# Moving the bottom-MLP work into the final embedding tables, with the matching waits at the hand-over to the interaction phase

A Trainium2 kernel in raw Bass, reviewed for correctness before it was run.

## The reference

~~~python
import numpy as np
import jax
import jax.numpy as jnp
def _softmax(x, axis=-1):
    return jax.nn.softmax(x, axis=axis)
def _gelu(x):
    return jax.nn.gelu(x, approximate=True)
def _silu(x):
    return jax.nn.silu(x)
def _sigmoid(x):
    return jax.nn.sigmoid(x)
def _layernorm(x, axis=-1, eps=1e-05):
    m = jnp.mean(x, axis=axis, keepdims=True)
    v = jnp.var(x, axis=axis, keepdims=True)
    return (x - m) / jnp.sqrt(v + eps)
def _scatter_add(tgt, idx, src, axis=0):
    return tgt.at[idx].add(src)
def _segment_sum(src, seg, n):
    return jax.ops.segment_sum(src, seg, n)
kernel_name = 'mk_rec_standalone_d1_rec_r8_165e10'
def setup_inputs(seed: int=0):
    np.random.seed(seed)
    _w = jnp.asarray
    def _rec_inputs():
        import jax
        import jax.numpy as jnp
        _rk = jax.random.key(seed)
        r_dense_x = -0.00338568 + 1.0005 * jax.random.normal(jax.random.fold_in(_rk, 1), (2048, 13), jnp.float32)
        r_sparse_off = jax.random.randint(jax.random.fold_in(_rk, 2), (26, 2048), 0, 2048, jnp.int32)
        return (r_dense_x, r_sparse_off)
    r_dense_x, r_sparse_off = _rec_inputs()
    def _L0_rec_setup():
        import jax, jax.numpy as jnp
        import numpy as np
        NUM_SPARSE = 26
        EMB_ROWS = 12500
        D = 64
        B = 2048
        NUM_DENSE = 13
        NUM_FEA = NUM_SPARSE + 1
        def _emb_bag_sum(table, idx, off):
            seg = jnp.searchsorted(off, jnp.arange(idx.shape[0]), side='right') - 1
            return jax.ops.segment_sum(table[idx], seg, num_segments=off.shape[0])
        def _forward(dense_x, sparse_off, sparse_idx, emb_tables, W_bot0, b_bot0, W_bot1, b_bot1, W_bot2, b_bot2, W_top0, b_top0, W_top1, b_top1, W_top2, b_top2):
            x = jax.nn.relu(dense_x @ W_bot0 + b_bot0)
            x = jax.nn.relu(x @ W_bot1 + b_bot1)
            x = jax.nn.relu(x @ W_bot2 + b_bot2)
            pooled = jax.vmap(_emb_bag_sum)(emb_tables, sparse_idx, sparse_off)
            T = jnp.concatenate([x[:, None, :], jnp.transpose(pooled, (1, 0, 2))], axis=1)
            Z = jnp.einsum('bik,bjk->bij', T, T)
            li, lj = np.triu_indices(NUM_FEA, k=1)
            z = jnp.concatenate([x, Z[:, li, lj]], axis=1)
            y = jax.nn.relu(z @ W_top0 + b_top0)
            y = jax.nn.relu(y @ W_top1 + b_top1)
            y = y @ W_top2 + b_top2
            return jax.nn.sigmoid(y[:, 0])
        key = jax.random.key(seed)
        ks = jax.random.split(key, 12)
        inp = {}
        inp['dense_x'] = jax.random.normal(ks[0], (B, NUM_DENSE), dtype=jnp.float32)
        inp['sparse_off'] = jnp.tile(jnp.arange(B, dtype=jnp.int64)[None, :], (NUM_SPARSE, 1))
        inp['sparse_idx'] = jax.random.randint(ks[1], (NUM_SPARSE, B), 0, EMB_ROWS, dtype=jnp.int64)
        inp['emb_tables'] = jax.random.uniform(ks[2], (NUM_SPARSE, EMB_ROWS, D), dtype=jnp.float32, minval=-0.01, maxval=0.01)
        def lin(k, fan_in, fan_out):
            lim = (6.0 / (fan_in + fan_out)) ** 0.5
            return jax.random.uniform(k, (fan_in, fan_out), dtype=jnp.float32, minval=-lim, maxval=lim)
        inp['W_bot0'] = lin(ks[3], NUM_DENSE, 512)
        inp['b_bot0'] = jnp.zeros((512,), jnp.float32)
        inp['W_bot1'] = lin(ks[4], 512, 256)
        inp['b_bot1'] = jnp.zeros((256,), jnp.float32)
        inp['W_bot2'] = lin(ks[5], 256, D)
        inp['b_bot2'] = jnp.zeros((D,), jnp.float32)
        inter = NUM_FEA * (NUM_FEA - 1) // 2 + D
        inp['W_top0'] = lin(ks[6], inter, 512)
        inp['b_top0'] = jnp.zeros((512,), jnp.float32)
        inp['W_top1'] = lin(ks[7], 512, 256)
        inp['b_top1'] = jnp.zeros((256,), jnp.float32)
        inp['W_top2'] = lin(ks[8], 256, 1)
        inp['b_top2'] = jnp.zeros((1,), jnp.float32)
        return inp
    _L0_rec_all = _L0_rec_setup()
    _L0_rec_in = {k: v for k, v in _L0_rec_all.items() if k in ('sparse_idx', 'emb_tables', 'W_bot0', 'b_bot0', 'W_bot1', 'b_bot1', 'W_bot2', 'b_bot2', 'W_top0', 'b_top0', 'W_top1', 'b_top1', 'W_top2', 'b_top2')}
    del _L0_rec_all
    return {'r_dense_x': r_dense_x, 'r_sparse_off': r_sparse_off, 'L0_rec_sparse_idx': _L0_rec_in['sparse_idx'], 'L0_rec_emb_tables': _L0_rec_in['emb_tables'], 'L0_rec_W_bot0': _L0_rec_in['W_bot0'], 'L0_rec_b_bot0': _L0_rec_in['b_bot0'], 'L0_rec_W_bot1': _L0_rec_in['W_bot1'], 'L0_rec_b_bot1': _L0_rec_in['b_bot1'], 'L0_rec_W_bot2': _L0_rec_in['W_bot2'], 'L0_rec_b_bot2': _L0_rec_in['b_bot2'], 'L0_rec_W_top0': _L0_rec_in['W_top0'], 'L0_rec_b_top0': _L0_rec_in['b_top0'], 'L0_rec_W_top1': _L0_rec_in['W_top1'], 'L0_rec_b_top1': _L0_rec_in['b_top1'], 'L0_rec_W_top2': _L0_rec_in['W_top2'], 'L0_rec_b_top2': _L0_rec_in['b_top2']}
def reference(r_dense_x, r_sparse_off, L0_rec_sparse_idx, L0_rec_emb_tables, L0_rec_W_bot0, L0_rec_b_bot0, L0_rec_W_bot1, L0_rec_b_bot1, L0_rec_W_bot2, L0_rec_b_bot2, L0_rec_W_top0, L0_rec_b_top0, L0_rec_W_top1, L0_rec_b_top1, L0_rec_W_top2, L0_rec_b_top2):
    import jax
    import jax.numpy as jnp
    def _L0_rec_ref(dense_x, sparse_off, sparse_idx, emb_tables, W_bot0, b_bot0, W_bot1, b_bot1, W_bot2, b_bot2, W_top0, b_top0, W_top1, b_top1, W_top2, b_top2):
        import jax, jax.numpy as jnp
        import numpy as np
        NUM_SPARSE = 26
        EMB_ROWS = 12500
        D = 64
        B = 2048
        NUM_DENSE = 13
        NUM_FEA = NUM_SPARSE + 1
        def _emb_bag_sum(table, idx, off):
            seg = jnp.searchsorted(off, jnp.arange(idx.shape[0]), side='right') - 1
            return jax.ops.segment_sum(table[idx], seg, num_segments=off.shape[0])
        def _forward(dense_x, sparse_off, sparse_idx, emb_tables, W_bot0, b_bot0, W_bot1, b_bot1, W_bot2, b_bot2, W_top0, b_top0, W_top1, b_top1, W_top2, b_top2):
            x = jax.nn.relu(dense_x @ W_bot0 + b_bot0)
            x = jax.nn.relu(x @ W_bot1 + b_bot1)
            x = jax.nn.relu(x @ W_bot2 + b_bot2)
            pooled = jax.vmap(_emb_bag_sum)(emb_tables, sparse_idx, sparse_off)
            T = jnp.concatenate([x[:, None, :], jnp.transpose(pooled, (1, 0, 2))], axis=1)
            Z = jnp.einsum('bik,bjk->bij', T, T)
            li, lj = np.triu_indices(NUM_FEA, k=1)
            z = jnp.concatenate([x, Z[:, li, lj]], axis=1)
            y = jax.nn.relu(z @ W_top0 + b_top0)
            y = jax.nn.relu(y @ W_top1 + b_top1)
            y = y @ W_top2 + b_top2
            return jax.nn.sigmoid(y[:, 0])
        return _forward(dense_x, sparse_off, sparse_idx, emb_tables, W_bot0, b_bot0, W_bot1, b_bot1, W_bot2, b_bot2, W_top0, b_top0, W_top1, b_top1, W_top2, b_top2)
    y = _L0_rec_ref(r_dense_x, r_sparse_off, L0_rec_sparse_idx, L0_rec_emb_tables, L0_rec_W_bot0, L0_rec_b_bot0, L0_rec_W_bot1, L0_rec_b_bot1, L0_rec_W_bot2, L0_rec_b_bot2, L0_rec_W_top0, L0_rec_b_top0, L0_rec_W_top1, L0_rec_b_top1, L0_rec_W_top2, L0_rec_b_top2)
    return y
_drawn_inputs = setup_inputs
def setup_inputs(seed=0):
    import zlib
    import numpy as np
    out = dict(_drawn_inputs(seed))
    spreads = {'L0_rec_b_bot0': (0.0, 0.8),
     'L0_rec_b_bot1': (0.0, 0.8),
     'L0_rec_b_bot2': (0.0, 2.0),
     'L0_rec_b_top0': (0.0, 0.467),
     'L0_rec_b_top1': (0.0, 0.8)}
    factors = {'r_dense_x': 6.814,
     'L0_rec_emb_tables': 8.0,
     'L0_rec_W_bot0': 6.688,
     'L0_rec_W_bot1': 5.025,
     'L0_rec_W_bot2': 5.611,
     'L0_rec_W_top2': 3.123}
    for name, (base, spread) in spreads.items():
        noise = np.random.default_rng([zlib.crc32(name.encode()), seed]).standard_normal(out[name].shape)
        drawn = base * np.exp(spread * noise) if base else spread * noise
        out[name] = jnp.asarray(drawn.astype(out[name].dtype))
    for name, factor in factors.items():
        out[name] = (out[name] * factor).astype(out[name].dtype)
    return out
~~~

## The kernel before

This version passed the check below.

~~~python
from contextlib import ExitStack
import concourse.bass as bass
from concourse import mybir
F32 = mybir.dt.float32
BF16 = mybir.dt.bfloat16
F16 = mybir.dt.float16
I32 = mybir.dt.int32
ALU = mybir.AluOpType
ACT = mybir.ActivationFunctionType
AX = mybir.AxisListType
P = 128
T = 26
FEA = T + 1
ROWS = 12500
D = 64
B = 2048
NB = B // P
HALF = B // 2
STEPS = 2 * NB - 1
DENSE, H0, H1 = 13, 512, 256
Y0, Y1 = 512, 256
CH = 256
NCH = B // CH
HCH = CH // 2
QUAD = 4
FPAD = 32
PAD = FPAD - FEA
NJ = (T - PAD + QUAD - 1) // QUAD
SUB = 4
UNITS = HCH // (SUB * QUAD)
GB = 2 * SUB * QUAD
BANK = 512
BEATS = 8
ROWS_LEFT = NB + NB // 2 - 1
LAG = NB - 2
def build(nc, off, idx, tables, xT, Wb0, bb0, Wb1, bb1, Wb2, bb2, Wt0, bt0, Wt1, bt1, Wt2, bt2, out):
    with ExitStack() as ctx:
        def sb(name, shape, dt=F32):
            return ctx.enter_context(nc.sbuf_tensor(name, shape, dt))
        def sem(name):
            return ctx.enter_context(nc.semaphore(name))
        featT = sb("featT", [P, FEA * HALF])
        wt0 = sb("wt0", [P, NJ, Y0])
        z = sb("z", [P, 2, NJ, 2, HCH])
        x_sb = sb("x_sb", [DENSE, B])
        still = sb("still", [P, 2, GB, FPAD])
        moving = sb("moving", [P, 2, GB // QUAD, 2, QUAD, T])
        NR = NB * D
        loop = sb("loop", [P, 2 * NR + 16 * P + NR])
        ge_lo = sb("ge_lo", [P, NB, P], BF16)
        eq_hi = sb("eq_hi", [P, NB, NB], BF16)
        lt_hi = sb("lt_hi", [P, NB, NB], BF16)
        lo_all = sb("lo_all", [P, (T + 1) * NB], F16)
        hi_all = sb("hi_all", [P, (T + 1) * NB], F16)
        lo_slot = sb("lo_slot", [P, NB])
        idx_all = sb("idx_all", [P, (T + 2) * NB], I32)
        idx_slot = sb("idx_slot", [P, 2, NB], I32)
        seg = sb("seg", [P, 2, NB])
        k_row = sb("k_row", [1, T * 32], I32)
        ident = sb("ident", [P, P])
        iota_l = sb("iota_l", [P, P], BF16)
        ones = sb("ones", [P, P], BF16)
        zeros = sb("zeros", [P, P], BF16)
        iota_h = sb("iota_h", [P, NB])
        bag_base = sb("bag_base", [P, NB])
        wt2 = sb("wt2", [P, Y1 // P])
        bias = sb("bias", [P, 16])
        cb0, cb1, cb2, ct0, ct1, ct2 = 0, 4, 6, 7, 11, 13
        def parts(tile, *widths):
            at, found = 0, []
            for w in widths:
                found.append(tile[:, at:at + w])
                at += w
            return found
        rows, member, pooled = parts(loop, 2 * NR, 16 * P, NR)
        rows = rows.rearrange("p (a r) -> p a r", a=2)
        member = member.rearrange("p (s b) -> p s b", b=P)
        top0, top1, wt1, y_out = parts(loop, Y0 // P * CH, Y1 // P * CH, Y0 // P * Y1, 2 * CH)
        top0 = top0.rearrange("p (m c) -> p m c", c=CH)
        top1 = top1.rearrange("p (m c) -> p m c", c=CH)
        wt1 = wt1.rearrange("p (k n) -> p k n", n=Y1)
        early = z[:, :, :, :, :].rearrange("p s n h b -> p (s n h b)")
        wb0, wb1, wb2, hid0 = parts(early, H0, H0 // P * H1, H1 // P * D, H0 // P * CH)
        hid1 = still[:, :, :, :].rearrange("p s b f -> p (s b f)")[:, 0:H1 // P * CH]
        wb1 = wb1.rearrange("p (k n) -> p k n", n=H1)
        wb2 = wb2.rearrange("p (k n) -> p k n", n=D)
        hid0 = hid0.rearrange("p (m c) -> p m c", c=CH)
        hid1 = hid1.rearrange("p (m c) -> p m c", c=CH)
        wb0 = wb0[0:DENSE, :]
        late = featT[:, (FEA - 8) * HALF:]
        TN = T * NB
        PW = STEPS + LAG
        (thr_raw, thr_i, lo_i, hi_i, idx_raw, idx_base, passed, block_end, k_of_step, k_int, off0, thr) = parts(
            late, B, TN, TN, TN, TN, TN, (NB - 1) * PW, NB, 32, 32, 1, B + 1)
        thr_raw, thr_i, lo_i, hi_i, idx_raw, idx_base, k_int = (
            x.bitcast(I32) for x in (thr_raw, thr_i, lo_i, hi_i, idx_raw, idx_base, k_int))
        thr_raw, passed, k_of_step, k_int, off0, thr = (x[0:T, :] for x in (thr_raw, passed, k_of_step, k_int, off0, thr))
        ps = ctx.enter_context(nc.psum_tensor("ps", [P, 8 * BANK], F32))
        def bank(n, k=1):
            return ps[:, n * BANK:(n + k) * BANK]
        COUNTS = bank(3)[:, 0:NB]
        ACC = (0, 4)
        off_in, idx_in, w_in, x_in = sem("off_in"), sem("idx_in"), sem("w_in"), sem("x_in")
        top_in = sem("top_in")
        consts_ready = sem("consts_ready")
        pool_step = sem("pool_step")
        dve_step = sem("dve_step")
        idx_ready = sem("idx_ready")
        thr_ready = sem("thr_ready")
        thr_turned = sem("thr_turned")
        digit_ready = sem("digit_ready")
        hot_ready = sem("hot_ready")
        counts_ready = sem("counts_ready")
        seg_ready = sem("seg_ready")
        kint_ready = sem("kint_ready")
        krow_in = sem("krow_in")
        slot_ready = sem("slot_ready")
        rows_in = [[sem(f"rows_in_{par}{h}") for h in "ab"] for par in ("even_", "odd_")]
        member_ready = sem("member_ready")
        member_used = sem("member_used")
        acc_read = sem("acc_read")
        turned = sem("turned")
        turned_read = sem("turned_read")
        mlp_made = sem("mlp_made")
        mlp_read = sem("mlp_read")
        zeros_ready = sem("zeros_ready")
        staged = sem("staged")
        gram_made = sem("gram_made")
        gram_act = sem("gram_act")
        gram_dve = sem("gram_dve")
        spare_act = sem("spare_act")
        spare_dve = sem("spare_dve")
        x_placed = sem("x_placed")
        top_made = sem("top_made")
        top_read = sem("top_read")
        out_done = [sem("out_done_a"), sem("out_done_b")]
        pool_held, dve_held, pe_held = sem("pool_held"), sem("dve_held"), sem("pe_held")
        block = ctx.enter_context(nc.Block())
        def stair_registers(engine_type, t):
            _, ks = nc.values_load_multi_w_load_instructions(
                k_row[0:1, bass.ds(t * 32, STEPS)], engines=(engine_type,), min_val=0, max_val=NB - 1,
                skip_runtime_bounds_check_because="k is a count of at most 15 blocks")
            return [nc.s_assert_within(k, max(0, s - NB + 1), min(NB - 1, s),
                                       skip_runtime_bounds_check_because="the staircase stays within the blocks")
                    for s, k in enumerate(ks)]
        def beat_steps(u):
            return range(4 * u, min(4 * u + 4, STEPS))
        def each_chunk(engine, do):
            do(0, 0, True, False)
            with engine.Fori(0, NCH // 2 - 1) as i:
                do(2 * i + 1, 1, False, False)
                do(2 * i + 2, 0, False, False)
            do(NCH - 1, 1, False, True)
        def copy_unit(eng, copy, cs, spare, done, c, slot, u):
            unit, par, col = UNITS * c + u, u % 2, u * SUB * QUAD
            eng.wait_ge(gram_made, unit + 5)
            banks = ps[:, (4 + 2 * par) * BANK:(6 + 2 * par) * BANK].rearrange("p (g h j) -> p h g j", h=2, g=SUB)
            def z_of(bag):
                return z[:, slot, :, :, col + bag:col + SUB * QUAD:QUAD].rearrange("p n h g -> p h g n")
            for bag in cs:
                last = copy(z_of(bag)[0:FPAD], banks[32 * bag:32 * bag + 32, :, :, bag * T:bag * T + NJ])
            last.then_inc(spare, 1)
            for m in (1, 2, 3, 0):
                if m == 0:
                    eng.wait_ge(spare, unit + 1)
                r = FPAD if m else FEA
                n = len(range(1 + PAD + m, FEA, QUAD))
                for bag in cs:
                    first = bag * T + PAD + m
                    last = copy(z_of(bag)[32 * m:32 * m + r, :, :, 0:n],
                                banks[32 * bag:32 * bag + r, :, :, first:first + (n - 1) * QUAD + 1:QUAD])
            last.then_inc(done, 1)
        def bags_of(at, rows_of, first, end):
            return featT[rows_of, first * HALF:end * HALF].rearrange("p (f b) -> p b f", b=HALF)[
                :, bass.ds(at, GB)]
        def stage_still(copy, at, slot, first, end):
            copy(still[:, slot, :, first:end], bags_of(at, slice(0, P), first, end))
            if first == 0:
                copy(still[:, slot, :, FEA:], bags_of(at, slice(0, P), 0, PAD))
        def stage_moving(copy, at, slot, half, first, end):
            first = max(first, 1)
            rows_of = slice(D * half, D * half + D)
            return copy(moving[rows_of, slot, :, half, :, first - 1:end - 1],
                        bags_of(at, rows_of, first, end).rearrange("p (g b) f -> p g b f", b=QUAD))
        def gram_unit(c, u):
            pe, unit = nc.tensor, UNITS * c + u
            if u % 2 == 0:
                pe.wait_ge(staged, UNITS // 2 * c + (u // 2 + 1))
            pe.wait_ge(gram_act, unit + 1)
            pe.wait_ge(gram_dve, unit + 1)
            slot = u // 2 % 2
            for g in range(SUB):
                group = SUB * (u % 2) + g
                at = (4 + 2 * (u % 2)) * BANK + 2 * P * g
                last = pe.matmul(ps[:, at:at + 2 * P].rearrange("p (h j) -> p h j", h=2)[:, :, 0:QUAD * T],
                                 still[:, slot, QUAD * group:QUAD * (group + 1)].rearrange("p b f -> p (b f)"),
                                 moving[:, slot, group].rearrange("p h b f -> p h (b f)"), start=True, stop=True)
            last.then_inc(gram_made, 1)
        MLP_FROM = T // 2 - 1 - NCH
        MLP_TILES = (0, 1, 2, 3), (4, 5, 6)
        @block.sync
        def _(sp):
            sp.dma_start(idx_raw, idx).then_inc(idx_in, 16)
            sp.dma_start(thr_raw, off).then_inc(off_in, 16)
            sp.dma_start(x_sb[:, :], xT).then_inc(x_in, 16)
            sp.dma_start(wb0, Wb0).then_inc(x_in, 16)
            sp.dma_start(wb1, Wb1.rearrange("(k p) n -> p k n", p=P)).then_inc(x_in, 16)
            sp.dma_start(wb2, Wb2.rearrange("(k p) n -> p k n", p=P)).then_inc(x_in, 16)
            for col, vec, n, w in ((cb0, bb0, H0, P), (cb1, bb1, H1, P), (cb2, bb2, D, D),
                                   (ct0, bt0, Y0, P), (ct1, bt1, Y1, P), (ct2, bt2, 1, 1)):
                sp.dma_start(bias[0:w, col:col + n // w], vec).then_inc(w_in, 16)
            sp.dma_start(wt2[:, :], Wt2).then_inc(w_in, 16)
            sp.dma_start(wt0[:, :, :], Wt0).then_inc(w_in, 16)
            sp.wait_ge(kint_ready, 1)
            sp.dma_start(k_row[0:1, :].rearrange("a (t s) -> a t s", t=T), k_int).then_inc(krow_in, 16)
            sp.wait_ge(turned_read, T + 2)
            sp.dma_start(wt1, Wt1.rearrange("(k p) n -> p k n", p=P)).then_inc(top_in, 16)
            answer = out.rearrange("a (h c b) -> a c h b", h=2, c=NCH)
            for c in range(NCH):
                sp.wait_ge(top_read, 7 * (c + 2))
                sp.dma_start(answer[:, c], y_out[0:1, (c % 2) * CH:(c % 2 + 1) * CH].rearrange(
                    "a (h b) -> a h b", h=2)).then_inc(out_done[c % 2], 16)
            for done in out_done:
                sp.wait_ge(done, 16 + 16 * NCH // 2)
        W_IN = 8 * 16
        @block.gpsimd
        def _(pool):
            g = nc.gpsimd
            small = dict(channel_multiplier=0, allow_small_or_imprecise_dtypes=True)
            g.iota(idx_base, [[ROWS, T], [0, NB]], base=0, channel_multiplier=0).then_inc(consts_ready, 1)
            g.memset(ident[:, :], 0.0).then_inc(pool_step, 1)
            pool.wait_ge(pool_step, 1)
            g.affine_select(out=ident[:, :], in_=ident[:, :], compare_op=ALU.not_equal, fill=1.0, base=0,
                            pattern=[[-1, P]], channel_multiplier=1).then_inc(consts_ready, 1)
            g.iota(block_end, [[P, NB]], base=P, **small).then_inc(consts_ready, 1)
            g.iota(iota_l[:, :], [[1, P]], base=0, **small).then_inc(consts_ready, 1)
            g.iota(iota_h[:, :], [[1, NB]], base=0, **small).then_inc(consts_ready, 1)
            g.iota(bag_base[:, :], [[P, NB]], base=0, **small).then_inc(consts_ready, 1)
            g.memset(ones[:, :], 1.0).then_inc(consts_ready, 1)
            g.memset(zeros[:, :], 0.0).then_inc(consts_ready, 1)
            table_rows = tables.rearrange("t r d -> (t r) d")
            with pool.Fori(0, T // 2) as it:
                for par in range(2):
                    for h in range(2):
                        pool.wait_ge(slot_ready, 4 * it + 2 * par + h + 1)
                        pool.sem_inc(pool_held, 1)
                        for k in range(h * NB // 2, (h + 1) * NB // 2):
                            g.indirect_dma_start(
                                rows[:, par, k * D:(k + 1) * D], None, table_rows,
                                bass.IndirectOffsetOnAxis(ap=idx_slot[:, par, k:k + 1], axis=0),
                            ).then_inc(rows_in[par][h], 16)
            g.memset(moving[0:D, :, :, 1], 0.0).then_inc(pool_step, 1)
            g.memset(moving[D:P, :, :, 0], 0.0).then_inc(pool_step, 1)
            pool.wait_ge(pool_step, 3)
            pool.wait_ge(turned_read, T + 1)
            g.memset(z[32:D, :, NJ - 1], 0.0).then_inc(zeros_ready, 1)
        CONSTS = 8
        @block.vector
        def _(dve):
            v = nc.vector
            chain = [0]
            def link(ins):
                chain[0] += 1
                ins.then_inc(dve_step, 1)
                dve.wait_ge(dve_step, chain[0])
            dve.wait_ge(idx_in, 16)
            dve.wait_ge(consts_ready, 1)
            v.memset(idx_all[:, TN:], 0)
            v.tensor_tensor(idx_all[:, 0:TN], idx_raw, idx_base, ALU.add).then_inc(idx_ready, 1)
            v.memset(pooled, 0.0).then_inc(acc_read, 1)
            dve.wait_ge(off_in, 16)
            v.memset(lo_all[:, TN:], 0.0)
            v.memset(hi_all[:, TN:], 0.0)
            v.memset(thr[:, 0:1], 0.0)
            v.memset(thr[:, B:B + 1], float(B))
            v.tensor_copy(off0, thr_raw[:, 0:1])
            link(v.tensor_copy(thr[:, 1:B], thr_raw[:, 1:B]))
            s = B // 2
            while s:
                n = B // (2 * s)
                mid = thr[:, s:s + (n - 1) * 2 * s + 1:2 * s]
                left = thr[:, 0:(n - 1) * 2 * s + 1:2 * s]
                right = thr[:, 2 * s:2 * s + (n - 1) * 2 * s + 1:2 * s]
                link(v.tensor_tensor(mid, mid, left, ALU.max))
                link(v.tensor_tensor(mid, mid, right, ALU.min))
                s //= 2
            link(v.tensor_scalar(off0, off0, 0.0, None, ALU.max))
            v.tensor_tensor(thr[:, 0:1], off0, thr[:, 1:2], ALU.min).then_inc(thr_ready, 1)
            dve.wait_ge(consts_ready, CONSTS)
            table = passed.rearrange("p (k j) -> p k j", k=NB - 1)
            v.memset(table[:, :, 0:LAG + 1], 0.0)
            v.memset(table[:, :, LAG + NB:], 1.0)
            starts = thr[:, P:B:P].rearrange("p (k j) -> p k j", k=1).broadcast_to([T, NB - 1, NB - 1])
            ends = block_end[0:T, 0:NB - 1].rearrange("p (k j) -> p k j", j=1).broadcast_to([T, NB - 1, NB - 1])
            link(v.tensor_tensor(table[:, :, LAG + 1:LAG + NB], starts, ends, ALU.is_ge))
            diagonal = passed[:, LAG:LAG + (NB - 1) * (PW - 1)].rearrange("p (k s) -> p s k", k=NB - 1)
            v.memset(k_int, 0)
            link(v.tensor_reduce(k_of_step[:, 0:STEPS], diagonal[:, 0:STEPS, :], AX.X, ALU.add))
            v.tensor_copy(k_int[:, 0:STEPS], k_of_step[:, 0:STEPS]).then_inc(kint_ready, 1)
            dve.wait_ge(thr_turned, 1)
            link(v.tensor_copy(thr_i.rearrange("p (t c) -> p c t", t=T),
                               bank(0)[:, 0:TN].rearrange("p (c t) -> p c t", t=T)))
            link(v.tensor_scalar(lo_i, thr_i, P - 1, None, ALU.bitwise_and))
            link(v.tensor_scalar(hi_i, thr_i, 7, None, ALU.arith_shift_right))
            link(v.tensor_copy(lo_all[:, 0:TN], lo_i))
            link(v.tensor_copy(hi_all[:, 0:TN], hi_i))
            def digits(t):
                hi = hi_all[:, bass.ds(t * NB, NB)].rearrange("p (c h) -> p c h", h=1).broadcast_to([P, NB, NB])
                io = iota_h[:, :].rearrange("p (c h) -> p c h", c=1).broadcast_to([P, NB, NB])
                v.tensor_tensor(eq_hi[:, :, :], hi, io, ALU.is_equal)
                v.tensor_tensor(lt_hi[:, :, :], hi, io, ALU.is_lt)
                v.tensor_copy(lo_slot[:, :], lo_all[:, bass.ds(t * NB, NB)]).then_inc(digit_ready, 1)
                dve.wait_ge(digit_ready, t + 1)
                dve.sem_inc(dve_held, 1)
            def low_digit(c):
                return v.tensor_scalar(ge_lo[:, c, :], iota_l[:, :], lo_slot[:, c:c + 1], None, ALU.is_ge)
            def find_seg(par, t):
                dve.wait_ge(counts_ready, t + 1)
                v.tensor_scalar(seg[:, par, :], COUNTS, -1.0, None, ALU.add).then_inc(seg_ready, 1)
            digits(0)
            for c in range(NB):
                last = low_digit(c)
            last.then_inc(hot_ready, 1)
            find_seg(0, 0)
            def table_sums(par, t):
                ks = stair_registers(mybir.EngineType.DVE, t)
                dve.wait_ge(seg_ready, t + 1)
                dve.sem_inc(dve_held, 1)
                for u in range(BEATS):
                    s1 = beat_steps(u)[-1]
                    seen = STEPS * t + STEPS + (s1 - 16) + 1 if s1 >= 16 else STEPS * t + min(s1 + 16, STEPS - 1) + 1
                    dve.wait_ge(member_used, seen)
                    dve.sem_inc(dve_held, 1)
                    for s in beat_steps(u):
                        last = v.tensor_scalar(member[:, s % 16, :], iota_l[:, :], bag_base[:, bass.ds(ks[s] * -1 + s, 1)],
                                               seg[:, par, bass.ds(ks[s], 1)], ALU.add, ALU.is_equal)
                    last.then_inc(member_ready, 1)
                    if u == 0:
                        digits(t + 1)
                    for c in range(4 * u, min(4 * u + 4, NB)):
                        last = low_digit(c)
                    if u == 3:
                        last.then_inc(hot_ready, 1)
                find_seg(1 - par, t + 1)
            dve.wait_ge(krow_in, 16)
            with dve.Fori(0, T // 2) as it:
                for par in range(2):
                    table_sums(par, 2 * it + par)
            def stage(at, slot, first=0, end=FEA):
                stage_still(v.tensor_copy, at, slot, first, end)
                for half in range(2):
                    last = stage_moving(v.tensor_copy, at, slot, half, first, end)
                if end == FEA:
                    last.then_inc(staged, 1)
            dve.wait_ge(turned_read, T + 1)
            for batch in range(2):
                stage(GB * batch, batch, 0, T)
            dve.wait_ge(turned_read, T + 2)
            for batch in range(2):
                stage(GB * batch, batch, T)
            def chunk(c, slot, first, last):
                if not first:
                    dve.wait_ge(top_made, 7 * c - 3)
                for u in range(UNITS):
                    if u % 2 == 0 and not (first and u == 0) and not (last and u == UNITS - 2):
                        dve.wait_ge(gram_made, UNITS * c + u + 4)
                        stage(HCH * c + GB * (u // 2 + 1), (u // 2 + 1) % 2)
                    copy_unit(dve, v.tensor_copy, (3,), spare_dve, gram_dve, c, slot, u)
            each_chunk(dve, chunk)
        @block.scalar
        def _(act):
            a = nc.scalar
            def hand_indices(par, t, h):
                w = NB // 2
                a.copy(idx_slot[:, par, h * w:(h + 1) * w],
                       idx_all[:, bass.ds(t * NB + h * w, w)]).then_inc(slot_ready, 1)
            def mlp_tile(c, half, i):
                act.wait_ge(mlp_made, 7 * c + 7 * NCH // 2 * half + i + 1)
                src = bank(6 + i % 2)[:, 0:CH]
                if i < 4:
                    a.activation(hid0[:, i, :], src, ACT.Relu, bias=bias[:, cb0 + i:cb0 + i + 1]).then_inc(mlp_read, 1)
                elif i < 6:
                    a.activation(hid1[:, i - 4, :], src, ACT.Relu,
                                 bias=bias[:, cb1 + i - 4:cb1 + i - 3]).then_inc(mlp_read, 1)
                else:
                    a.activation(featT[D * half:D * half + D, bass.ds(c * CH, CH)], src[0:D, :],
                                 ACT.Relu, bias=bias[0:D, cb2:cb2 + 1]).then_inc(mlp_read, 1)
            def copy_turned(par, t):
                act.wait_ge(turned, t + 1)
                a.copy(featT[:, bass.ds(t * HALF, HALF)], bank(ACC[par], 2)).then_inc(turned_read, 1)
            def table(par, t, tile=None):
                tiles = MLP_TILES[par] if tile else ()
                for i in tiles[:1]:
                    tile(i)
                copy_turned(1 - par, t)
                for i in tiles[1:3]:
                    tile(i)
                act.wait_ge(member_used, t * STEPS + STEPS + ROWS_LEFT)
                hand_indices(par, t + 2, 0)
                for i in tiles[3:]:
                    tile(i)
                act.wait_ge(member_used, t * STEPS + 2 * STEPS)
                hand_indices(par, t + 2, 1)
                a.copy(pooled.rearrange("p (j h d) -> p h j d", h=2, d=D),
                       bank(ACC[par], 2).rearrange("p (h j d) -> p h j d", h=2, d=D)).then_inc(acc_read, 1)
            act.wait_ge(idx_ready, 1)
            for par in range(2):
                for h in range(2):
                    hand_indices(par, par, h)
            act.wait_ge(w_in, W_IN)
            act.wait_ge(thr_turned, 1)
            with act.Fori(0, MLP_FROM) as it:
                for par in range(2):
                    table(par, 2 * it + par)
            for half in range(2):
                with act.Fori(0, NCH // 2) as c:
                    for par in range(2):
                        table(par, 2 * c + (2 * MLP_FROM + NCH * half + par), lambda i: mlp_tile(c, half, i))
            for par in range(2):
                table(par, T - 2 + par)
            copy_turned(1, T)
            def top_tile(c, slot, i):
                act.wait_ge(top_made, 7 * c + i + 8)
                if i < 4:
                    a.activation(top0[:, i, :], bank(i)[:, 0:CH], ACT.Relu,
                                 bias=bias[:, ct0 + i:ct0 + i + 1]).then_inc(top_read, 1)
                elif i < 6:
                    a.activation(top1[:, i - 4, :], bank(i - 4)[:, 0:CH], ACT.Relu,
                                 bias=bias[:, ct1 + i - 4:ct1 + i - 3]).then_inc(top_read, 1)
                else:
                    act.wait_ge(out_done[slot], 8 * c + (16 - 8 * slot))
                    a.activation(y_out[0:1, slot * CH:(slot + 1) * CH], bank(2)[0:1, 0:CH], ACT.Sigmoid,
                                 bias=bias[0:1, ct2:ct2 + 1]).then_inc(top_read, 1)
            def chunk(c, slot, first, last):
                if not first:
                    act.wait_ge(top_made, 7 * c - 3)
                for u in range(UNITS):
                    copy_unit(act, a.copy, (0, 1, 2), spare_act, gram_act, c, slot, u)
                    if u == UNITS - 2:
                        for half in range(2):
                            x = a.copy(z[D:P, slot, NJ - 1, half, :],
                                       featT[D * half:D * half + D, bass.ds(c * HCH, HCH)])
                        x.then_inc(x_placed, 1)
                    if u and not first:
                        top_tile(c - 1, 1 - slot, u - 1)
            each_chunk(act, chunk)
            for i in range(7):
                top_tile(NCH - 1, 1, i)
        @block.tensor
        def _(pe):
            mm = nc.tensor.matmul
            pe.sem_inc(member_used, STEPS)
            pe.sem_inc(turned_read, 1)
            pe.sem_inc(mlp_read, 1)
            pe.sem_inc(gram_made, 4)
            pe.sem_inc(gram_act, 2)
            pe.sem_inc(gram_dve, 2)
            pe.sem_inc(top_made, 7)
            pe.sem_inc(top_read, 7)
            pe.sem_inc(out_done[0], 16)
            pe.sem_inc(out_done[1], 16)
            pe.wait_ge(consts_ready, CONSTS)
            pe.wait_ge(thr_ready, 1)
            for c in range(NB):
                last = nc.tensor.transpose(bank(0)[:, c * T:(c + 1) * T], thr[:, c * P:(c + 1) * P], ident[0:T, 0:T])
            last.then_inc(thr_turned, 1)
            def count(t):
                pe.wait_ge(hot_ready, t + 1)
                for c in range(NB):
                    mm(COUNTS, ones[:, :], lt_hi[:, c, :], start=(c == 0), stop=False)
                for c in range(NB):
                    last = mm(COUNTS, ge_lo[:, c, :], eq_hi[:, c, :], start=False, stop=(c == NB - 1))
                last.then_inc(counts_ready, 1)
            count(0)
            def top_tile(c, slot, i):
                zc = z[:, slot].rearrange("p n h b -> p n (h b)")
                if i == 0:
                    pe.wait_ge(x_placed, c + 1)
                    pe.wait_ge(gram_act, UNITS * c + (UNITS + 2))
                    pe.wait_ge(gram_dve, UNITS * c + (UNITS + 2))
                if i < 4:
                    pe.wait_ge(top_read, 7 * c + (5, 6, 7, 4)[i])
                    dst = bank(i)[:, 0:CH]
                    pairs = [(wt0[:, n, i * P:(i + 1) * P], zc[:, n]) for n in range(NJ)]
                else:
                    pe.wait_ge(top_read, 7 * c + (11, 11, 13)[i - 4])
                    if i < 6:
                        dst = bank(i - 4)[:, 0:CH]
                        pairs = [(wt1[:, k, (i - 4) * P:(i - 3) * P], top0[:, k, :]) for k in range(Y0 // P)]
                    else:
                        dst = bank(2)[0:1, 0:CH]
                        pairs = [(wt2[:, k:k + 1], top1[:, k, :]) for k in range(Y1 // P)]
                for k, (weights, columns) in enumerate(pairs):
                    last = mm(dst, weights, columns, start=(k == 0), stop=(k == len(pairs) - 1))
                last.then_inc(top_made, 1)
            def mlp_tile(c, half, i):
                n7 = 7 * c + 7 * NCH // 2 * half
                pe.wait_ge(mlp_read, n7 + (1, 1, 2, 3, 5, 5, 7)[i])
                if i < 4:
                    pe.sem_inc(pe_held, 1)
                dst = bank(6 + i % 2)[:, 0:CH]
                if i < 4:
                    mm(dst, wb0[:, i * P:(i + 1) * P], x_sb[:, bass.ds(half * HALF + c * CH, CH)],
                       start=True, stop=True).then_inc(mlp_made, 1)
                elif i < 6:
                    for k in range(H0 // P):
                        last = mm(dst, wb1[:, k, (i - 4) * P:(i - 3) * P], hid0[:, k, :],
                                  start=(k == 0), stop=(k == H0 // P - 1))
                    last.then_inc(mlp_made, 1)
                else:
                    for k in range(H1 // P):
                        last = mm(dst[0:D, :], wb2[:, k, :], hid1[:, k, :], start=(k == 0), stop=(k == H1 // P - 1))
                    last.then_inc(mlp_made, 1)
            def turn(par, t):
                pe.wait_ge(acc_read, t + 1)
                for j in range(NB // 2):
                    last = nc.tensor.transpose(bank(ACC[par], 2)[:, j * P:(j + 1) * P],
                                               pooled[:, j * P:(j + 1) * P], ident[:, :])
                last.then_inc(turned, 1)
            def table(par, it, t, tile=None):
                ks = stair_registers(mybir.EngineType.PE, t)
                acc = ACC[par]
                pe.wait_ge(turned_read, t + 1)
                for h in range(2):
                    mm(bank(acc + h)[:, 0:D], zeros[:, :], zeros[:, 0:D], start=True, stop=False, skip_group_check=True)
                pe.wait_ge(rows_in[par][0], 128 * it + 128)
                for u in range(BEATS):
                    if u == 2:
                        turn(1 - par, t)
                        pe.wait_ge(rows_in[par][1], 128 * it + 128)
                    pe.wait_ge(member_ready, t * BEATS + u + 1)
                    for s in beat_steps(u):
                        mm(ps[:, bass.ds(ks[s] * -D + (s * D + acc * BANK), D)], member[:, s % 16, :],
                           rows[:, par, bass.ds(ks[s] * D, D)], start=False, stop=(s == STEPS - 1),
                           skip_group_check=True).then_inc(member_used, 1)
                    if u == 5:
                        count(t + 1)
                    if tile and u % 2 == 0 and u // 2 < len(MLP_TILES[par]):
                        tile(MLP_TILES[par][u // 2])
            pe.wait_ge(krow_in, 16)
            pe.wait_ge(x_in, 64)
            pe.wait_ge(w_in, W_IN)
            with pe.Fori(0, MLP_FROM) as it:
                for par in range(2):
                    table(par, it, 2 * it + par)
            for half in range(2):
                it0 = MLP_FROM + NCH // 2 * half
                with pe.Fori(0, NCH // 2) as c:
                    for par in range(2):
                        table(par, c + it0, 2 * c + (2 * it0 + par), lambda i: mlp_tile(c, half, i))
            for par in range(2):
                table(par, T // 2 - 1, T - 2 + par)
            turn(1, T)
            pe.wait_ge(zeros_ready, 1)
            def chunk(c, slot, first, last):
                for u in range(UNITS):
                    gram_unit(c, u)
                    if u and not first:
                        top_tile(c - 1, 1 - slot, u - 1)
                if first:
                    pe.wait_ge(top_in, 16)
            each_chunk(pe, chunk)
            for i in range(7):
                top_tile(NCH - 1, 1, i)
_INS = ["off", "idx", "tables", "xT", "Wb0", "bb0", "Wb1", "bb1", "Wb2", "bb2", "Wt0", "bt0", "Wt1", "bt1", "Wt2", "bt2"]
def kernel(r_dense_x, r_sparse_off, L0_rec_sparse_idx, L0_rec_emb_tables, L0_rec_W_bot0, L0_rec_b_bot0,
           L0_rec_W_bot1, L0_rec_b_bot1, L0_rec_W_bot2, L0_rec_b_bot2, L0_rec_W_top0, L0_rec_b_top0,
           L0_rec_W_top1, L0_rec_b_top1, L0_rec_W_top2, L0_rec_b_top2):
    import numpy as np
    import concourse.bacc as bacc
    from concourse.bass_utils import run_bass_kernel_spmd as run
    def column(vec, w):
        return np.ascontiguousarray(np.asarray(vec).reshape(-1, w).T)
    w0 = np.asarray(L0_rec_W_top0)
    wt0 = np.zeros((P, NJ, Y0), w0.dtype)
    row = D
    for i in range(FEA):
        for j in range(i + 1, FEA):
            n, m = divmod(j - 1 - PAD, QUAD)
            at = (32 * m + i, n) if j > PAD else (FEA + i, j - 1)
            wt0[at] = w0[row]
            row += 1
    wt0[D:P, NJ - 1] = w0[0:D]
    data = {
        "off": np.asarray(r_sparse_off),
        "idx": np.ascontiguousarray(np.asarray(L0_rec_sparse_idx).reshape(T, NB, P).transpose(2, 0, 1).reshape(P, T * NB)),
        "tables": np.asarray(L0_rec_emb_tables),
        "xT": np.ascontiguousarray(np.asarray(r_dense_x).T),
        "Wb0": np.asarray(L0_rec_W_bot0), "bb0": column(L0_rec_b_bot0, P),
        "Wb1": np.asarray(L0_rec_W_bot1), "bb1": column(L0_rec_b_bot1, P),
        "Wb2": np.asarray(L0_rec_W_bot2), "bb2": column(L0_rec_b_bot2, D),
        "Wt0": wt0, "bt0": column(L0_rec_b_top0, P),
        "Wt1": np.asarray(L0_rec_W_top1), "bt1": column(L0_rec_b_top1, P),
        "Wt2": column(L0_rec_W_top2, P), "bt2": column(L0_rec_b_top2, 1),
    }
    nc = bacc.Bacc("TRN2", target_bir_lowering=False, num_devices=1)
    args = [nc.dram_tensor(n, data[n].shape, mybir.dt.from_np(data[n].dtype), kind="ExternalInput").ap() for n in _INS]
    out = nc.dram_tensor("out", (1, B), F32, kind="ExternalOutput").ap()
    build(nc, *args, out)
    result = run(nc, [data], core_ids=[0])
    return result.results[0]["out"].reshape(B)
~~~

## The change

The bottom MLP runs as tiles placed inside the embedding-table loop. The change starts it one pair of tables later, with `MLP_FROM = T // 2 - NCH`, so that the MLP trips end exactly on table 25 and the separate unrolled copy of the last two tables can be dropped from the scalar and tensor programs. Since the MLP now ends after the turn of table 24's sums has been copied out, the vector and GpSimd engines wait on the full `mlp_read` count before they reuse the memory the MLP borrowed. The result is a shorter program with the same arithmetic.

~~~diff
--- before.py
+++ after.py
@@ -195,9 +195,9 @@
                 last = pe.matmul(ps[:, at:at + 2 * P].rearrange("p (h j) -> p h j", h=2)[:, :, 0:QUAD * T],
                                  still[:, slot, QUAD * group:QUAD * (group + 1)].rearrange("p b f -> p (b f)"),
                                  moving[:, slot, group].rearrange("p h b f -> p h (b f)"), start=True, stop=True)
             last.then_inc(gram_made, 1)
-        MLP_FROM = T // 2 - 1 - NCH
+        MLP_FROM = T // 2 - NCH
         MLP_TILES = (0, 1, 2, 3), (4, 5, 6)
         @block.sync
         def _(sp):
             sp.dma_start(idx_raw, idx).then_inc(idx_in, 16)
@@ -251,9 +251,9 @@
                             ).then_inc(rows_in[par][h], 16)
             g.memset(moving[0:D, :, :, 1], 0.0).then_inc(pool_step, 1)
             g.memset(moving[D:P, :, :, 0], 0.0).then_inc(pool_step, 1)
             pool.wait_ge(pool_step, 3)
-            pool.wait_ge(turned_read, T + 1)
+            pool.wait_ge(mlp_read, 7 * NCH + 1)
             g.memset(z[32:D, :, NJ - 1], 0.0).then_inc(zeros_ready, 1)
         CONSTS = 8
         @block.vector
         def _(dve):
@@ -351,8 +351,9 @@
                 for half in range(2):
                     last = stage_moving(v.tensor_copy, at, slot, half, first, end)
                 if end == FEA:
                     last.then_inc(staged, 1)
+            dve.wait_ge(mlp_read, 7 * NCH + 1)
             dve.wait_ge(turned_read, T + 1)
             for batch in range(2):
                 stage(GB * batch, batch, 0, T)
             dve.wait_ge(turned_read, T + 2)
@@ -415,10 +416,8 @@
             for half in range(2):
                 with act.Fori(0, NCH // 2) as c:
                     for par in range(2):
                         table(par, 2 * c + (2 * MLP_FROM + NCH * half + par), lambda i: mlp_tile(c, half, i))
-            for par in range(2):
-                table(par, T - 2 + par)
             copy_turned(1, T)
             def top_tile(c, slot, i):
                 act.wait_ge(top_made, 7 * c + i + 8)
                 if i < 4:
@@ -547,10 +546,8 @@
                 it0 = MLP_FROM + NCH // 2 * half
                 with pe.Fori(0, NCH // 2) as c:
                     for par in range(2):
                         table(par, c + it0, 2 * c + (2 * it0 + par), lambda i: mlp_tile(c, half, i))
-            for par in range(2):
-                table(par, T // 2 - 1, T - 2 + par)
             turn(1, T)
             pe.wait_ge(zeros_ready, 1)
             def chunk(c, slot, first, last):
                 for u in range(UNITS):
~~~

## The check

The check is the build for the chip, then a run in the instruction-level simulator with its race detector on. The run must end, and the outputs must be finite and agree with the reference within bounds. The ways it can end:

A. it passes
B. a data race: two accesses to the same memory (SBUF, PSUM or DRAM) that nothing orders, a PSUM bank conflict among them
C. a semaphore race: a wait that different increments can meet, or an increment or clear that is not ordered with a wait and can change what the wait sees
D. deadlock or hang: instructions wait on each other for ever, whether the build finds the cycle, the simulator stops, or the run times out
E. NaN or inf turns up in an output or on the way
F. wrong values: finite, but they differ from the reference by more than the check allows
G. a read of memory that was never written or still holds another tile's data, or an access out of bounds
H. the build refuses the kernel: no space, an operand or instruction that the hardware rules do not allow, or a check of the builder such as low-precision accumulation
I. the chip stops the program with an error

## The review, before the run

**Table coverage.** `MLP_FROM` goes from 4 to 5. The plain loop covers tables 0–9. The two MLP loops cover `2*c + (10 + 8*half + par)`, which is 10–17 and 18–25. That is 26 tables, each visited once, on ACT and on PE (`2 * it0` with `it0` = 5 or 9).
- PE's gather wait `128 * it + 128` reaches 1664 at `it` = 12, matching Pool's 13 trips of eight DMAs per half.
- The calls `turn(1, T)` and `copy_turned(1, T)` still follow table 25, whose `par` is 1.

**Dynamic indices.** Tables 24 and 25 are now addressed by register.
- `hand_indices` reaches `t + 2` = 27 and ends at column 448, the width of `idx_all`.
- `k_row` is read up to 831 of 832 columns.
- `featT` in `copy_turned` stays at feature 25 inside the loop.

**Count on `mlp_read`.** PE adds 1 at the start and ACT adds one for each of 7·8 = 56 tiles. The total is 57, and the new waits ask for `7 * NCH + 1` = 57. Every increment is needed, nothing is added later, and the seed precedes ACT's first increment through `mlp_made`. No other mix of increments can meet these waits.

**Least trusted place: the memory borrowed by the MLP.** In table 25 ACT runs tile 4, then `copy_turned(0, 25)`, then tiles 5 and 6. The wait `turned_read >= T + 1` can therefore pass while tiles 5 and 6 are live. Each reuse needs another order:
- `hid1` lies in `still`. ACT writes it in tiles 4 and 5 and PE reads it in tile 6. DVE's first `stage` overwrites it, now behind `dve.wait_ge(mlp_read, 7 * NCH + 1)`. Increment 57 follows ACT's wait for `mlp_made` 56, so PE's reads are over.
- Feature 0 of `featT` is written by tile 6 and read by `stage(..., 0, T)`. The same wait covers it.
- `wb1` occupies columns 512–1535 of `early`. Pool's `z[32:D, :, NJ - 1]` covers 1280–1535 and 2816–3071, so it hits `wb1`, which tile 5 reads. Pool now waits for 57.
- `hid0` and the other weights are overwritten by `copy_unit`, which waits for `gram_made`. PE raises that only after `staged` and `zeros_ready`, both behind 57.
- `wt1` overlays `rows` and `member`, not MLP memory. SP waits for `turned_read` 28, after PE's last table.

**PSUM.** MLP tiles use banks 6 and 7, table sums 0–1 and 4–5, counts bank 3. Gram unit 1 writes banks 6 and 7. PE reaches it only after `zeros_ready` and `staged`, hence after ACT's last MLP read. Gram unit 0 uses banks 4 and 5 after `copy_turned(1, T)`, because `staged` needs `turned_read` 28. The Trainium skill page on PSUM says that two engines on one bank and quadrant at once raise a collision; none is introduced.

**Deadlock.** The table body is unchanged. In table 25 PE issues tile 4 at beat 0, `turn` and tile 5 at beat 2, and tile 6 at beat 4. ACT consumes them in that order before it waits for step 23 and then for all steps. In table 24 tile 3 is issued at beat 6, and ACT asks for it after `ROWS_LEFT`, which beat 5 satisfies. `acc_read` reaches 27 for `turn(1, T)`. Pool waits on `mlp_read` after all its gathers, and PE needs `zeros_ready` only after the last turn, so there is no cycle. DVE's new wait comes after its whole table loop.

**Other checks.**
- `slot_ready` reaches 56 and Pool needs 52.
- `still` is fully rewritten before gram: features 0–25 and the pad, then 26.
- `moving` gets its zero halves from Pool before `zeros_ready`.
- The ACT write of feature 26 is disjoint from DVE's reads of 0–25.
- The arithmetic, dtypes and weights are untouched, so the numerics are those of the passing version.
- No new buffer, semaphore or instruction form appears.

Chances: A 0.93, B 0.02, C 0.01, D 0.015, E 0.003, F 0.008, G 0.004, H 0.008, I 0.002.

Forecast: A

## The result

The version passed the check.

## An earlier try

An earlier version of this change failed with a data race:

~~~text
RaceCondition: Single-core race (core 0)
WRITE(z) without proper synchronization with prior op READ(z) which is PE instruction #2005, but this WRITE is only synchronized with PE instructions through #1997.
Prior Instruction I-6539 :  PE Matmult out=[dt.float32@ps_set+3584:[[4096, 128], [1, 256]]] in=[dt.float32@z_set+2432:[[3072, 128], [1, 256]], dt.float32@z_set+1408:[[3072, 128], [1, 128]]] start_tensor_calc=False stop_tensor_calc=True tile_size=(128, 128) tile_position=(0, 0)  update:S[mlp_made]++1
Current Instruction I-227 :  PL Memset wait:S[turned_read]>=27 out=[dt.float32@z_set+99584:[[3072, 32], [1536, 2], [1, 256]]] mode=Const constant=0  update:S[zeros_ready]++1
~~~

From that version to this one:

~~~diff
--- before.py
+++ after.py
@@ -252,7 +252,7 @@
             g.memset(moving[0:D, :, :, 1], 0.0).then_inc(pool_step, 1)
             g.memset(moving[D:P, :, :, 0], 0.0).then_inc(pool_step, 1)
             pool.wait_ge(pool_step, 3)
-            pool.wait_ge(turned_read, T + 1)
+            pool.wait_ge(mlp_read, 7 * NCH + 1)
             g.memset(z[32:D, :, NJ - 1], 0.0).then_inc(zeros_ready, 1)
         CONSTS = 8
         @block.vector
@@ -352,6 +352,7 @@
                     last = stage_moving(v.tensor_copy, at, slot, half, first, end)
                 if end == FEA:
                     last.then_inc(staged, 1)
+            dve.wait_ge(mlp_read, 7 * NCH + 1)
             dve.wait_ge(turned_read, T + 1)
             for batch in range(2):
                 stage(GB * batch, batch, 0, T)
~~~

## Which parts matter

Each of these was run through the same check:

- the change without its part at lines 199 to 199 (from `MLP_FROM = T // 2 - 1 - NCH`) of the kernel before: deadlocked ("DeadlockException: Deadlock detected! / simulate(): machine quiescent with 33 timeline(s) still parked — deadlock: /   core 0 I-2291: parked on SemWait { wait: SyncWait { sync_type: semaphore, id: 125, ant_name: Some("turned"), wait_mode: sem_ge_imm, wait_value: Some(27), wait_reg: None }, receive_overhead_ns: 8 }")
- the change without its part at lines 255 to 255 (from `pool.wait_ge(turned_read, T + 1)`) of the kernel before: failed with a data race ("RaceCondition: Single-core race (core 0) / WRITE(z) without proper synchronization with prior op READ(z) which is PE instruction #2005, but this WRITE is only synchronized with PE instructions through #1997. / Prior Instruction I-6540 :  PE Matmult out=[dt.float32@ps_set+3584:[[4096, 128], [1, 256]]] in=[dt.float32@z_set+2432:[[3072, 128], [1, 256]], dt.float32@z_set+1408:[[3072, 128], [1, 128]]] start_tensor_calc=False stop_tensor_calc=True tile_size=(128, 128) tile_position=(0, 0)  update:S[mlp_made]++1")
- the change without its part at lines 355 to 355 (from `dve.wait_ge(turned_read, T + 1)`) of the kernel before: passed the check

## Why

**Why the hand-over is the risk.** `MLP_FROM = T // 2 - NCH` makes the plain loop cover tables 0–9 and the MLP loops cover 10–17 and 18–25. Before the change the MLP ended in table 23, so reaching `turned_read` 27 implied that every MLP tile was finished. Now ACT runs tile 4 of the last trip, then `copy_turned(0, 25)`, which raises `turned_read` to 1 + 26 = 27, then tiles 5 and 6. A wait for `T + 1` no longer covers those two tiles.

**Pool against `wb1`: the wait that is needed.** `z` has 3072 columns per partition.
- `wb1` takes columns 512–1535. `z[32:D, :, NJ - 1]` takes 1280–1535 and 2816–3071 on partitions 32–63, so only the first range meets `wb1`.
- The earlier try kept `pool.wait_ge(turned_read, T + 1)`. The matmul in its report reads `z` at 1408 = 512 + 3·256 + 128 and 2432 = 1664 + 3·256, and writes 3584, which is bank 7. That is tile 5 with `k` = 3.
- The reported gap from PE #1997 to #2005 fits beat 2: after the turn come four step matmuls and then four tile-5 matmuls. This is an inference from the numbering.
- Leaving the part at line 255 out gives the same race.
- `pool.wait_ge(mlp_read, 7 * NCH + 1)` asks for 57, the seed plus 56 tiles. ACT's last increment follows its wait for `mlp_made` 56, which PE raises after its last MLP read.
- By count, 56 would also protect this memset, because tile 6 does not read `wb1`. A value of 55 would not, because it is met once ACT has read tile 4. Neither was run.

**DVE against `hid1`: ordered twice.** `hid1` is columns 0–511 of `still`, which the first `stage` overwrites.
- DVE's last act in the table loop is `find_seg(1 - par, t + 1)` with `t` = 25. It waits for `counts_ready` 27.
- PE raises that in `count(t + 1)` at beat 5, after issuing tile 6 at beat 4. PE's reads of `hid1` therefore come first.
- Feature 0 is safe too. The early stages read bag columns 0–63, while the last tile 6 writes columns 768–1023 on partitions 64–127. Later stages come after `turned_read` 28, raised after tile 6 in ACT's order.
- The run without the new `dve.wait_ge(mlp_read, 7 * NCH + 1)` passed. The line is a spare guard; moving `count` before tile 6 would make it necessary (not run).

**Table count and the dropped tail.** The new `MLP_FROM` and the removal of the tail belong together. With the old value and no tail, only tables 0–23 run.
- In ACT's program, `copy_turned(1, T)` follows the MLP loops and waits for `turned` 27. In PE's program, `turn(1, T)` follows its MLP loops and waits for `acc_read` 27.
- `acc_read` stops at 1 + 24 = 25, so PE never turns and `turned` stays at 24. ACT waits for PE, and PE waits for two table copies that no code performs.
- The report shows the wait for `turned` 27 among 33 parked timelines. The others are not printed.

**PSUM.** MLP tiles use banks 6 and 7. Gram unit 1 writes the same banks, but PE needs `staged` first, and DVE stages feature 26 only after `turned_read` 28. ACT raises that after tile 6. The seeds on `gram_act` and `gram_dve` give no order here.

**Not settled.** No timing is shown, so the gain from dropping the tail is unknown. The passing run without the DVE line agrees with the `counts_ready` path, but no run removes that path.

## On a chip

The simulator pass gives no chip timing and no run on silicon; nothing shown covers either. The Trainium skill page on PSUM says that the chip neither stalls nor arbitrates when two engines meet in one bank and quadrant, but reports an error, so the order from ACT's last reads of banks 6 and 7 to the gram units' writes there rests entirely on the semaphores in the code.

## The review in hindsight

The forecast was right. The deciding step was table 25: the review saw that `turned_read >= T + 1` "can therefore pass while tiles 5 and 6 are live", and worked out that the Pool memset meets `wb1` in columns 1280–1535. The earlier try's race lies in that range: the reported memset starts at column 1280 and the reported matmul reads columns 1408–1535.

One gap stands beside it. What the review wrote there is true, since the wait does give that order, but it did not ask whether the wait was needed. The review said "Each reuse needs another order" and credited DVE's new wait with protecting `hid1` and feature 0. The run without that line passed. DVE's `find_seg` at the end of table 25 already waits for `counts_ready` 27, which PE raises after tile 6. For feature 0, the first two stages read columns 0–63 while the last tile 6 writes 768–1023. Following DVE's own program back one step, and PE's beats 4 and 5, would have shown that the wait was redundant. The letter did not depend on it.

The review checked coverage with the new `MLP_FROM`, but did not say that the new value and the deleted tail stand or fall together.

## What to carry to other kernels

When work is moved later in a pipeline, list every buffer that it borrows and recheck each wait that stood for "that work is over". Here the wait for `turned_read` `T + 1` stopped meaning this, and a wait on the work's own count kept the memset off live weights. Before calling a new wait necessary, look for an order already given by the waiter's last earlier wait. When a tail is deleted, recount the trips against the final waits, since a shortfall parks the engines.
